# Reordering of the routing stages in the software-pipelined first phase, on the tensor, scalar and vector engines

A Trainium2 kernel in raw Bass, reviewed for correctness before it was run.

## The reference

~~~python
import numpy as np
import jax
import jax.numpy as jnp
def _softmax(x, axis=-1):
    return jax.nn.softmax(x, axis=axis)
def _gelu(x):
    return jax.nn.gelu(x, approximate=True)
def _silu(x):
    return jax.nn.silu(x)
def _sigmoid(x):
    return jax.nn.sigmoid(x)
def _layernorm(x, axis=-1, eps=1e-05):
    m = jnp.mean(x, axis=axis, keepdims=True)
    v = jnp.var(x, axis=axis, keepdims=True)
    return (x - m) / jnp.sqrt(v + eps)
def _scatter_add(tgt, idx, src, axis=0):
    return tgt.at[idx].add(src)
def _segment_sum(src, seg, n):
    return jax.ops.segment_sum(src, seg, n)
kernel_name = 'mk_seq_postln_d1_jaxref_r8_f89119'
def setup_inputs(seed: int=0):
    np.random.seed(seed)
    _w = jnp.asarray
    def _L0_attn_setup():
        import jax, jax.numpy as jnp
        import numpy as np
        from jax import lax
        B, T, D, H, K = (4, 256, 128, 512, 3)
        EPS = 1e-06
        def _rmsnorm(z, w):
            return z * lax.rsqrt(jnp.mean(z * z, axis=-1, keepdims=True) + EPS) * w
        key = jax.random.key(seed)
        ks = jax.random.split(key, 12)
        return {'x': jax.random.normal(ks[0], (B, T, D), jnp.float32), 'norm_w': jnp.ones((D,), jnp.float32), 'conv_w': jax.random.normal(ks[1], (D, 1, K), jnp.float32) * 0.1, 'conv_b': jax.random.normal(ks[2], (D,), jnp.float32) * 0.01, 'a': jnp.tanh(jax.random.normal(ks[3], (D,), jnp.float32)), 'b': jax.random.normal(ks[4], (D,), jnp.float32), 'mlp_norm_w': jnp.ones((D,), jnp.float32), 'w_gate': jax.random.normal(ks[5], (D, H), jnp.float32) * D ** (-0.5), 'b_gate': jnp.zeros((H,), jnp.float32), 'w_up': jax.random.normal(ks[6], (D, H), jnp.float32) * D ** (-0.5), 'b_up': jnp.zeros((H,), jnp.float32), 'w_down': jax.random.normal(ks[7], (H, D), jnp.float32) * H ** (-0.5), 'b_down': jnp.zeros((D,), jnp.float32)}
    _L0_attn_in = _L0_attn_setup()
    def _L0_ffn_setup():
        import jax, jax.numpy as jnp
        import numpy as np
        H = 128
        I = 88
        E = 64
        TOP_K = 8
        NG = 8
        TOPK_GROUP = 4
        N_SHARED = 2
        ROUTED_SCALE = 2.5
        S_I = I * N_SHARED
        def _route(x, gate_w, gate_bias):
            T = x.shape[0]
            logits = x @ gate_w.T
            scores = jax.nn.sigmoid(logits)
            scores_for_choice = scores + gate_bias[None, :]
            grp = scores_for_choice.reshape(T, NG, E // NG)
            group_scores = jnp.sum(jax.lax.top_k(grp, 2)[0], axis=-1)
            _, gidx = jax.lax.top_k(group_scores, TOPK_GROUP)
            gmask = jnp.zeros((T, NG), dtype=scores.dtype).at[jnp.arange(T)[:, None], gidx].set(1.0)
            emask = jnp.repeat(gmask, E // NG, axis=1)
            masked = jnp.where(emask > 0, scores_for_choice, 0.0)
            _, topk_idx = jax.lax.top_k(masked, TOP_K)
            topk_w = jnp.take_along_axis(scores, topk_idx, axis=1)
            topk_w = topk_w / (jnp.sum(topk_w, axis=-1, keepdims=True) + 1e-20)
            topk_w = topk_w * ROUTED_SCALE
            rw = jnp.zeros((T, E), dtype=scores.dtype).at[jnp.arange(T)[:, None], topk_idx].add(topk_w)
            return rw
        def _mlp(x, gw, uw, dw):
            return jax.nn.silu(x @ gw.T) * (x @ uw.T) @ dw.T
        key = jax.random.key(seed)
        ks = jax.random.split(key, 10)
        sc = 0.02
        return {'hidden_states': jax.random.normal(ks[0], (1, 128, H), dtype=jnp.float32), 'gate_w': sc * jax.random.normal(ks[1], (E, H), dtype=jnp.float32), 'gate_bias': sc * jax.random.normal(ks[2], (E,), dtype=jnp.float32), 'Wg': sc * jax.random.normal(ks[3], (E, I, H), dtype=jnp.float32), 'Wu': sc * jax.random.normal(ks[4], (E, I, H), dtype=jnp.float32), 'Wd': sc * jax.random.normal(ks[5], (E, H, I), dtype=jnp.float32), 'Sg': sc * jax.random.normal(ks[6], (S_I, H), dtype=jnp.float32), 'Su': sc * jax.random.normal(ks[7], (S_I, H), dtype=jnp.float32), 'Sd': sc * jax.random.normal(ks[8], (H, S_I), dtype=jnp.float32)}
    _L0_ffn_in = _L0_ffn_setup()
    _d = {'L0_attn_x': _L0_attn_in['x'], 'L0_attn_norm_w': _L0_attn_in['norm_w'], 'L0_attn_conv_w': _L0_attn_in['conv_w'], 'L0_attn_conv_b': _L0_attn_in['conv_b'], 'L0_attn_a': _L0_attn_in['a'], 'L0_attn_b': _L0_attn_in['b'], 'L0_attn_mlp_norm_w': _L0_attn_in['mlp_norm_w'], 'L0_attn_w_gate': _L0_attn_in['w_gate'], 'L0_attn_b_gate': _L0_attn_in['b_gate'], 'L0_attn_w_up': _L0_attn_in['w_up'], 'L0_attn_b_up': _L0_attn_in['b_up'], 'L0_attn_w_down': _L0_attn_in['w_down'], 'L0_attn_b_down': _L0_attn_in['b_down'], 'L0_ffn_gate_w': _L0_ffn_in['gate_w'], 'L0_ffn_gate_bias': _L0_ffn_in['gate_bias'], 'L0_ffn_Wg': _L0_ffn_in['Wg'], 'L0_ffn_Wu': _L0_ffn_in['Wu'], 'L0_ffn_Wd': _L0_ffn_in['Wd'], 'L0_ffn_Sg': _L0_ffn_in['Sg'], 'L0_ffn_Su': _L0_ffn_in['Su'], 'L0_ffn_Sd': _L0_ffn_in['Sd']}
    _x0 = _d['L0_attn_x']
    _d['L0_attn_x'] = jax.random.normal(jax.random.fold_in(jax.random.key(seed), 1), (4, 1024, 128), dtype=_x0.dtype)
    del _x0
    return _d
def reference(L0_attn_x, L0_attn_norm_w, L0_attn_conv_w, L0_attn_conv_b, L0_attn_a, L0_attn_b, L0_attn_mlp_norm_w, L0_attn_w_gate, L0_attn_b_gate, L0_attn_w_up, L0_attn_b_up, L0_attn_w_down, L0_attn_b_down, L0_ffn_gate_w, L0_ffn_gate_bias, L0_ffn_Wg, L0_ffn_Wu, L0_ffn_Wd, L0_ffn_Sg, L0_ffn_Su, L0_ffn_Sd):
    def _L0_attn_ref(x, norm_w, conv_w, conv_b, a, b, mlp_norm_w, w_gate, b_gate, w_up, b_up, w_down, b_down):
        import jax, jax.numpy as jnp
        import numpy as np
        from jax import lax
        B, T, D, H, K = (4, 256, 128, 512, 3)
        EPS = 1e-06
        def _rmsnorm(z, w):
            return z * lax.rsqrt(jnp.mean(z * z, axis=-1, keepdims=True) + EPS) * w
        y = _rmsnorm(x, norm_w)
        y_conv = lax.conv_general_dilated(y.transpose(0, 2, 1), conv_w, window_strides=(1,), padding=[(K // 2, K // 2)], dimension_numbers=('NCH', 'OIH', 'NCH'), feature_group_count=D) + conv_b[None, :, None]
        y_conv = y_conv.transpose(0, 2, 1)
        s = jnp.tanh(a)
        by = b * y
        def step(h, by_t):
            h = s * h + by_t
            return (h, h)
        _, y_ssm = lax.scan(step, jnp.zeros((x.shape[0], x.shape[2]), x.dtype), by.transpose(1, 0, 2))
        y_ssm = y_ssm.transpose(1, 0, 2)
        x = x + y_conv + y_ssm
        z = _rmsnorm(x, mlp_norm_w)
        h = jax.nn.silu(z @ w_gate + b_gate) * (z @ w_up + b_up)
        return x + h @ w_down + b_down
    def _L0_ffn_ref(hidden_states, gate_w, gate_bias, Wg, Wu, Wd, Sg, Su, Sd):
        import jax, jax.numpy as jnp
        import numpy as np
        H = 128
        I = 88
        E = 64
        TOP_K = 8
        NG = 8
        TOPK_GROUP = 4
        N_SHARED = 2
        ROUTED_SCALE = 2.5
        S_I = I * N_SHARED
        def _route(x, gate_w, gate_bias):
            T = x.shape[0]
            logits = x @ gate_w.T
            scores = jax.nn.sigmoid(logits)
            scores_for_choice = scores + gate_bias[None, :]
            grp = scores_for_choice.reshape(T, NG, E // NG)
            group_scores = jnp.sum(jax.lax.top_k(grp, 2)[0], axis=-1)
            _, gidx = jax.lax.top_k(group_scores, TOPK_GROUP)
            gmask = jnp.zeros((T, NG), dtype=scores.dtype).at[jnp.arange(T)[:, None], gidx].set(1.0)
            emask = jnp.repeat(gmask, E // NG, axis=1)
            masked = jnp.where(emask > 0, scores_for_choice, 0.0)
            _, topk_idx = jax.lax.top_k(masked, TOP_K)
            topk_w = jnp.take_along_axis(scores, topk_idx, axis=1)
            topk_w = topk_w / (jnp.sum(topk_w, axis=-1, keepdims=True) + 1e-20)
            topk_w = topk_w * ROUTED_SCALE
            rw = jnp.zeros((T, E), dtype=scores.dtype).at[jnp.arange(T)[:, None], topk_idx].add(topk_w)
            return rw
        def _mlp(x, gw, uw, dw):
            return jax.nn.silu(x @ gw.T) * (x @ uw.T) @ dw.T
        B, S, _ = hidden_states.shape
        x = hidden_states.reshape(B * S, H)
        rw = _route(x, gate_w, gate_bias)
        expert_out = jax.vmap(lambda gw_, uw_, dw_: _mlp(x, gw_, uw_, dw_))(Wg, Wu, Wd)
        routed = jnp.einsum('eth,te->th', expert_out, rw)
        shared = _mlp(x, Sg, Su, Sd)
        out = (routed + shared).reshape(B, S, H)
        return out
    x = L0_attn_x
    x = _layernorm(x + _L0_attn_ref(x, L0_attn_norm_w, L0_attn_conv_w, L0_attn_conv_b, L0_attn_a, L0_attn_b, L0_attn_mlp_norm_w, L0_attn_w_gate, L0_attn_b_gate, L0_attn_w_up, L0_attn_b_up, L0_attn_w_down, L0_attn_b_down), axis=-1)
    x = _layernorm(x + _L0_ffn_ref(x, L0_ffn_gate_w, L0_ffn_gate_bias, L0_ffn_Wg, L0_ffn_Wu, L0_ffn_Wd, L0_ffn_Sg, L0_ffn_Su, L0_ffn_Sd), axis=-1)
    return x
_drawn_inputs = setup_inputs
def setup_inputs(seed=0):
    import zlib
    import numpy as np
    out = dict(_drawn_inputs(seed))
    spreads = {'L0_attn_norm_w': (1.0, 0.2),
     'L0_attn_mlp_norm_w': (1.0, 0.2),
     'L0_attn_b_gate': (0.0, 0.302),
     'L0_attn_b_up': (0.0, 0.294),
     'L0_attn_b_down': (0.0, 0.1)}
    factors = {'L0_attn_conv_b': 8.0,
     'L0_ffn_gate_w': 8.0,
     'L0_ffn_gate_bias': 8.0,
     'L0_ffn_Wg': 8.0,
     'L0_ffn_Wu': 8.0,
     'L0_ffn_Wd': 8.0,
     'L0_ffn_Sg': 8.0,
     'L0_ffn_Su': 8.0,
     'L0_ffn_Sd': 8.0}
    for name, (base, spread) in spreads.items():
        noise = np.random.default_rng([zlib.crc32(name.encode()), seed]).standard_normal(out[name].shape)
        drawn = base * np.exp(spread * noise) if base else spread * noise
        out[name] = jnp.asarray(drawn.astype(out[name].dtype))
    for name, factor in factors.items():
        out[name] = (out[name] * factor).astype(out[name].dtype)
    return out
~~~

## The kernel before

This version passed the check below.

Parts that the change does not touch are left out, as marked.

~~~python
from contextlib import ExitStack
import concourse.bass as bass
from concourse import mybir
F32 = mybir.dt.float32
BF16 = mybir.dt.bfloat16
I32 = mybir.dt.int32
U32 = mybir.dt.uint32
ALU = mybir.AluOpType
ACT = mybir.ActivationFunctionType
AX_X = mybir.AxisListType.X
P = 128
NB = 4
T = 1024
NT = NB * T // P
C = 512
CT = C // P
NC = NB * T // C
SC = T // C
HID = 512
NM = HID // P
E = 64
I = 88
K = 8
NG = 8
EG = E // NG
TOPG = 4
SJ = 2
ROUTED_SCALE = 2.5
RMS_EPS = 1e-6
LN_EPS = 1e-5
BIG = 1e30
GONE = -3e38
BATCHES = (3, 3, 2)
NBAT = len(BATCHES)
FIRST = [sum(BATCHES[:b]) for b in range(NBAT + 1)]
LAST = [f - 1 for f in FIRST[1:]]
ET = [n * CT * K + E for n in BATCHES]
ET0 = [sum(ET[:b]) for b in range(NBAT + 1)]
QUAD = 4
NQ = ET0[-1] // QUAD
Q0 = [e // QUAD for e in ET0]
UN = 4
SUM_AT = (15, 18, 21, 24, 26)
WT = 2
WT0 = NT - WT * (SUM_AT[0] - 1)
FILL_PARTS = 4
V_NORM, V_CW, V_CB, V_A, V_B, V_MN, V_BG, V_BU = 0, 1, 4, 5, 6, 7, 8, 8 + NM
NV = 8 + 2 * NM
M_LG, M_SS, M_YB = 0, 256, 264
H_RANK, H_CNT, H_END, H_START = 0, 256, 257, 320
GROUPS = ((0, 2), (2, 4), (4, NC))
def group_of(c):
    return max(g for g, (lo, hi) in enumerate(GROUPS) if lo <= c)
def batch_of(c):
    return max(b for b in range(NBAT) if FIRST[b] <= c)
def build(nc, x, vecs, w_gate, w_up, w_down, b_down, gate_wT, gate_bias, wgu, wd, sgu, sd, out, xs, os):
    with ExitStack() as ctx:
        def sb(name, shape, dt=F32):
            return ctx.enter_context(nc.sbuf_tensor(name, shape, dt))
        def psum(name, shape, dt=F32):
            return ctx.enter_context(nc.psum_tensor(name, shape, dt))
        def sem(name):
            return ctx.enter_context(nc.semaphore(name))
# ... lines 64 to 152 left out
        GU = psum("GU", [P, 4, 512])
        XT = psum("XT", [P, 512])
        HT = psum("HT", [P, 512])
        OT = psum("OT", [P, 512])
        MI = psum("MI", [P, 512])
# ... lines 158 to 162 left out
        s_zero = sem("s_zero")
        d_fill = [sem(f"d_fill{b}") for b in range(NBAT)]
        s_const = sem("s_const")
        s_cdve = sem("s_cdve")
# ... lines 167 to 213 left out
        s_wk = sem("s_wk")
        d_scat = [sem(f"d_scat{b}") for b in range(NBAT)]
        d_ld = [sem(f"d_ld{r}") for r in range(4)]
        d_st = [sem(f"d_st{r}") for r in range(4)]
# ... lines 218 to 246 left out
        def _(sp):
# ... lines 248 to 271 left out
            sp.dma_start(wd_sb[:, :], wd).then_inc(s_expw, 16)
            for b in range(1, NBAT):
                fill(b, FILL_PARTS)
            def load(b, q, u):
# ... lines 276 to 281 left out
            def load_next(q):
                if q + 4 < NQ:
                    b = max(i for i in range(NBAT) if Q0[i] <= q + 4)
                    if q + 4 == Q0[b]:
                        sp.wait_ge(d_scat[b], 16 * BATCHES[b] * CT * K)
                    sp.wait_ge(p_tx, q + 1)
                    load(b, q + 4 - Q0[b], q)
            def store_last(q):
                if q >= 3:
                    b = max(i for i in range(NBAT) if Q0[i] <= q - 3)
                    store(b, q - 3 - Q0[b], q + 1)
            sp.wait_ge(s_res, NC)
            sp.wait_ge(d_scat[0], 16 * BATCHES[0] * CT * K)
            for q in range(4):
                load(0, q, q)
            for b in range(NBAT):
                for q in range(Q0[b], Q0[b] + 4):
                    load_next(q)
# ... lines 300 to 315 left out
        def _(pool):
# ... lines 317 to 334 left out
            for c in range(NC):
                pool.wait_ge(d_x[c], 16)
                g.tensor_tensor(x1r[:, span(c), :], x_all[:, span(c), :],
                                bdown_sb[:, :].unsqueeze(1).to_broadcast([P, CT, P]), ALU.add).then_inc(s_xb, 1)
            for b in range(NBAT):
                pool.wait_ge(s_x1r, FIRST[b + 1])
                pool.wait_ge(s_slot, b + 1)
# ... lines 342 to 348 left out
            for c in range(NC):
                b = batch_of(c)
                if c == FIRST[b]:
                    for r in range(4):
# ... lines 353 to 356 left out
                    for k in range(K):
                        g.indirect_dma_start(
                            out=gbuf[:, c % 2, i, k, :], out_offset=None, in_=os[b],
                            in_offset=bass.IndirectOffsetOnAxis(ap=slots[:, t * K + k:t * K + k + 1], axis=0)
                        ).then_inc(d_gat[c], 16)
        @block.tensor
        def _(pe):
            mm = nc.tensor.matmul
            tr = nc.tensor.transpose
            def transpose_x(k):
                pe.wait_ge(d_x[k], 16)
                if k >= 3:
                    pe.wait_ge(s_res, k - 2)
                elif k:
                    pe.wait_ge(s_xT, k)
                for i, t in enumerate(tiles(k)):
                    ins = tr(XT[:, i * P:(i + 1) * P], x_all[:, t, :], ident[:, :])
                ins.then_inc(p_xT, 1)
            def spread(c):
                pe.wait_ge(s_diag, c + 1)
                if c >= 2:
                    pe.wait_ge(s_sh, SJ * (c - 2) + 1)
                elif c:
                    pe.wait_ge(s_h, NM * c - 1)
                mm(GU[:, 0, :], ones[:, :], diag, start=True, stop=True).then_inc(p_rs, 1)
            def transpose_y(k):
                pe.wait_ge(s_yr, k + 1)
                if k >= 2:
                    pe.wait_ge(s_v, k - 1)
                elif k:
                    pe.wait_ge(s_yT, k)
                for i in range(CT):
                    ins = tr(OT[:, i * P:(i + 1) * P], yr[:, i * P:(i + 1) * P], ident[:, :])
                ins.then_inc(p_yT, 1)
            def neighbour(k):
                if k < NC and k % SC < SC - 1:
                    pe.wait_ge(s_ycol, k // SC + 1)
                    mm(MI[:, M_YB:M_YB + 1], x_all[:, (k + 1) * CT, :], ycol[:, :], start=True,
                       stop=True).then_inc(p_yb, 1)
            def square_sums(k):
                pe.wait_ge(s_sq2, k + 1)
                for i in range(CT):
                    ins = mm(MI[:, M_SS + i:M_SS + i + 1], x2q[:, i * P:(i + 1) * P], ones[:, 0:1], start=True,
                             stop=True)
                ins.then_inc(p_ss2, 1)
            def mlp_block(c, m):
                pe.wait_ge(s_z, c + 1)
                if m >= 2:
                    pe.wait_ge(s_h, NM * c + m - 1)
                elif m and c >= 2:
                    pe.wait_ge(s_sh, SJ * (c - 1))
                mm(GU[:, 2 * (m % 2), :], wgate_sb[:, m * P:(m + 1) * P], zT, start=True, stop=True)
                if m == 1 and c:
                    logits(c - 1)
                mm(GU[:, 2 * (m % 2) + 1, :], wup_sb[:, m * P:(m + 1) * P], zT, start=True, stop=True).then_inc(p_gu, 1)
            def mlp_base(c):
                if c + 1 < NC:
                    pe.wait_ge(s_yT, c + 2)
                else:
                    pe.wait_ge(s_v, c)
                for i in range(CT):
                    tok = slice(i * P, (i + 1) * P)
                    mm(OT[:, tok], x2T[:, c % 2, tok], ident[:, :], start=(i == 0), stop=False, skip_group_check=True)
            def mlp_down(c, m):
                pe.wait_ge(s_h, NM * c + m + 1)
                for i in range(CT):
                    tok = slice(i * P, (i + 1) * P)
                    ins = mm(OT[:, tok], h_sb[:, m, tok], wdown_sb[:, m, :], start=False, stop=(m == NM - 1),
                             skip_group_check=True)
                if m == NM - 1:
                    ins.then_inc(p_dn, 1)
            def transpose_x1(c, k):
                pe.wait_ge(s_x1r, c + 1)
                if k < NC:
                    pe.wait_ge(s_xT, k + 1)
                else:
                    pe.wait_ge(s_res, c)
                for i, t in enumerate(tiles(c)):
                    ins = tr(XT[:, i * P:(i + 1) * P], x1r[:, t, :], ident[:, :])
                ins.then_inc(p_x1, 1)
            def logits(c):
                pe.wait_ge(s_x1T, c + 1)
                for i in range(CT):
                    ins = mm(MI[:, M_LG + i * E:M_LG + (i + 1) * E], x1T[:, i * P:(i + 1) * P], gatew_sb[:, :],
                             start=True, stop=True)
                ins.then_inc(p_lg, 1)
            def ranks(c):
                b = batch_of(c)
                pe.wait_ge(s_sel, c + 1)
                if c:
                    pe.wait_ge(s_key, c)
                if b and c == FIRST[b]:
                    pe.wait_ge(s_woff, b)
                for f in range(FIRST[b], c):
                    for t in range(f % 4 * CT, (f % 4 + 1) * CT):
                        mm(HT[:, 0:CT * E], ones_bf[:, :], sel[:, t, :].unsqueeze(1).to_broadcast([P, CT, E]),
                           start=(f == FIRST[b] and t % CT == 0), stop=False, skip_group_check=True)
                for i in range(CT - 1):
                    n = CT - 1 - i
                    mm(HT[:, (i + 1) * E:CT * E], ones_bf[:, :],
                       sel[:, c % 4 * CT + i, :].unsqueeze(1).to_broadcast([P, n, E]),
                       start=(c == FIRST[b] and i == 0), stop=False, skip_group_check=True)
                ins = mm(HT[:, 0:CT * E], before_bf[:, :], flat(sel[:, ring(c), :]), start=False, stop=True,
                         skip_group_check=True)
                if c in LAST:
                    n = BATCHES[b] * CT
                    for i in range(n):
                        t = (FIRST[b] * CT + i) % (4 * CT)
                        ins = mm(HT[0:E, H_CNT:H_CNT + 1], sel[:, t, :], ones_bf[:, 0:1], start=(i == 0),
                                 stop=(i == n - 1), skip_group_check=True)
                ins.then_inc(p_rank, 1)
            def starts(b):
                pe.wait_ge(s_nt, b + 1)
                mm(HT[:, H_START:H_START + E], ntile_bf[:, :].to_broadcast([E, P]), before_bf[0:E, 0:E], start=True,
                   stop=True)
                mm(HT[0:E, H_END:H_END + 1], before_bf[0:E, 0:E], ntile_bf[:, :], start=True, stop=False)
                mm(HT[0:E, H_END:H_END + 1], ident_bf[:, :], ntile_bf[:, :], start=False,
                   stop=True).then_inc(p_start, 1)
            def tile_experts(b):
                pe.wait_ge(s_ended, b + 1)
                mm(HT[0:1, 0:ET[b]], ones_bf[0:E, 0:1], ended[:, 0:ET[b]], start=True,
                   stop=True).then_inc(p_erow, 1)
            def shared_block(c, j, k):
                if k - 1 < NC:
                    pe.wait_ge(s_h, NM * (k - 1) + 3 + j)
                else:
                    pe.wait_ge(s_sh, SJ * (c - 1) + j + 1)
                mm(GU[0:I, 2 * j, :], sgu_sb[:, 0, j, :], x1T, start=True, stop=True)
                mm(GU[0:I, 2 * j + 1, :], sgu_sb[:, 1, j, :], x1T, start=True, stop=True).then_inc(p_sh, 1)
            def shared_down(c):
                pe.wait_ge(s_sh, SJ * (c + 1))
                for i in range(CT):
                    tok = slice(i * P, (i + 1) * P)
                    for j in range(SJ):
                        ins = mm(XT[:, tok], hs[0:I, j, tok], sd_sb[:, j, :], start=(j == 0), stop=(j == SJ - 1))
                ins.then_inc(p_sd, 1)
            def step(k):
                front, mlp, route = k < NC, 0 <= k - 1 < NC, k >= 2
                c = k - 2
                if k == 0:
                    transpose_y(1)
                if k == 1:
                    pe.wait_ge(s_mlpw, 48)
                if k == 2:
                    pe.wait_ge(s_shw, 64)
                if c - 1 in LAST:
                    starts(batch_of(c - 1))
                if mlp:
                    mlp_block(k - 1, 0)
                if route:
                    transpose_x1(c, k)
                if mlp:
                    mlp_block(k - 1, 1)
                elif route:
                    logits(c)
                if c - 1 in LAST:
                    tile_experts(batch_of(c - 1))
                if mlp:
                    mlp_block(k - 1, 2)
                if front:
                    square_sums(k)
                neighbour(k + 1)
                if mlp:
                    mlp_block(k - 1, 3)
                    mlp_base(k - 1)
                if route:
                    shared_block(c, 0, k)
                    shared_block(c, 1, k)
                if mlp:
                    for m in range(NM):
                        mlp_down(k - 1, m)
                if front:
                    spread(k)
                if k and k + 1 < NC:
                    transpose_y(k + 1)
                if route:
                    shared_down(c)
                if k + 1 < NC:
                    transpose_x(k + 1)
                if route:
                    ranks(c)
            pe.wait_ge(s_const, 2)
            transpose_x(0)
            neighbour(0)
            transpose_y(0)
            for k in range(NC + 2):
                step(k)
            starts(NBAT - 1)
            tile_experts(NBAT - 1)
            def weight_starts(q, which, size):
                return nc.values_load_multi_w_load_instructions(
                    woff[0:1, which, bass.ds(q * QUAD, QUAD)], engines=[mybir.EngineType.PE],
                    min_val=0, max_val=(E - 1) * size,
                    skip_runtime_bounds_check_because="expert numbers are clamped to E - 1")[1]
            def is_at_least(q, n):
                return not isinstance(q, int) or q >= n
            def tr_x(q, u):
                pe.wait_ge(d_ld[u % 4], (q // 4 + 1) * 16 if isinstance(q, int) else (q - u) * 4 + 16 * (u // 4 + 1))
                if is_at_least(q, 1):
                    pe.wait_ge(s_xg, q)
                for i in range(QUAD):
                    ins = tr(XT[:, i * P:(i + 1) * P], xl[:, u % 4, i * P:(i + 1) * P], ident[:, :])
                ins.then_inc(p_tx, 1)
            def gate_up(q, u):
                at = weight_starts(q, 0, 2 * I)
                if isinstance(q, int) and q == NQ - 1:
                    pe.wait_ge(s_xg, NQ)
                for i in range(QUAD):
                    r = u % 2
                    ins = mm(GU[:, 2 * r + i // 2, (i % 2) * 2 * I:(i % 2 + 1) * 2 * I], xg[:, r, i * P:(i + 1) * P],
                             wgu_sb[:, bass.ds(at[i], 2 * I)], start=True, stop=True)
                ins.then_inc(p_eg, 1)
            def tr_h(q, u):
                pe.wait_ge(s_eh, q + 1)
                if is_at_least(q, 1):
                    pe.wait_ge(s_ht, q)
                for i in range(QUAD):
                    ins = tr(HT[0:I, i * P:(i + 1) * P], eh[:, u % 2, i * I:(i + 1) * I], ident[:, :])
                ins.then_inc(p_th, 1)
            def down(q, u):
                at = weight_starts(q, 1, P)
                if isinstance(q, int) and q == NQ - 1:
                    pe.wait_ge(s_ht, NQ)
                if is_at_least(q, 1):
                    pe.wait_ge(s_eo, q)
                for i in range(QUAD):
                    ins = mm(OT[:, i * P:(i + 1) * P], hT[0:I, u % 2, i * P:(i + 1) * P],
                             wd_sb[:, bass.ds(at[i], P)], start=True, stop=True)
                ins.then_inc(p_eo, 1)
            def quad(q, u):
                if not (isinstance(q, int) and q + 2 >= NQ):
                    tr_x(q + 2, u + 2)
                if not (isinstance(q, int) and q + 1 >= NQ):
                    gate_up(q + 1, u + 1)
                tr_h(q, u)
                if not (isinstance(q, int) and q == 0):
                    down(q - 1, u + 3)
            pe.wait_ge(s_res, NC)
            pe.wait_ge(s_woff, NBAT)
            pe.wait_ge(s_expw, 32)
            tr_x(0, 0)
# ... lines 598 to 608 left out
        def _(act):
# ... lines 610 to 641 left out
            def neighbour(k):
                if k < NC and k % SC < SC - 1:
                    if k:
                        act.wait_ge(p_yb, k // SC)
# ... lines 646 to 664 left out
            def take_x(k):
                act.wait_ge(p_xT, k + 1)
                if k >= 2:
                    act.wait_ge(p_dn, k - 1)
                f(x2T[:, k % 2, :], XT[:, :], ACT.Identity, bias=vec[:, V_CB:V_CB + 1]).then_inc(s_xT, 1)
            def silu(c, m):
                n = NM * c + m
                act.wait_ge(p_gu, n + 1)
                if m >= 2:
                    act.wait_ge(s_h, n - 1)
                elif c >= 2:
                    act.wait_ge(s_sh, SJ * (c - 2) + m + 1)
                f(sil[:, m % 2, :], GU[:, 2 * (m % 2), :], ACT.Silu, bias=vec[:, V_BG + m:V_BG + m + 1]).then_inc(s_sil, 1)
            def take_x1(c):
                act.wait_ge(p_x1, c + 1)
                if c:
                    act.wait_ge(p_sh, SJ * c)
                f(x1T, XT[:, :], ACT.Copy).then_inc(s_x1T, 1)
            def squares(k):
                act.wait_ge(s_x2, k + 1)
                f(x2q, x2T[:, k % 2, :], ACT.Square).then_inc(s_sq2, 1)
            def scores(c):
                act.wait_ge(p_lg, c + 1)
                if c:
                    act.wait_ge(s_sel, c)
                f(flat(score), MI[:, M_LG:M_LG + CT * E], ACT.Sigmoid).then_inc(s_sc, 1)
            def shared_silu(c, j, k):
                n = SJ * c + j
                act.wait_ge(p_sh, n + 1)
                if k - 1 < NC:
                    act.wait_ge(s_h, NM * (k - 1) + 3 + j)
                else:
                    act.wait_ge(s_sh, SJ * (c - 1) + j + 1)
                f(sil[0:I, j, :], GU[0:I, 2 * j, :], ACT.Silu).then_inc(s_ssil, 1)
            row_squares(0)
            row_squares(1)
            root_x(0)
            norm_x(0)
            neighbour(0)
            take_y(0)
            take_x(0)
            norm_x(1)
            row_squares(2)
            take_y(1)
            row_squares(3)
            for k in range(NC + 2):
                front, mlp, route = k < NC, 0 <= k - 1 < NC, k >= 2
                if route:
                    root_v(k - 2)
                    norm_v(k - 2)
                if front and k:
                    take_x(k)
                if route:
                    nc.scalar.preload_act_table(ACT.Sigmoid)
                    take_x1(k - 2)
                    scores(k - 2)
                if k == 1:
                    for c in range(4, NC):
                        row_squares(c)
                if mlp:
                    silu(k - 1, 0)
                    silu(k - 1, 1)
                if front:
                    squares(k)
                neighbour(k + 1)
                if mlp:
                    silu(k - 1, 2)
                    silu(k - 1, 3)
                if route:
                    shared_silu(k - 2, 0, k)
                    shared_silu(k - 2, 1, k)
                nc.scalar.preload_act_table(ACT.Sqrt)
                if front:
                    root_x2(k)
                if k < 2:
                    root_x(k + 1)
                if k and k + 1 < NC:
                    norm_x(k + 1)
                    take_y(k + 1)
            def is_at_least(q, n):
                return not isinstance(q, int) or q >= n
            def take_x(q, u):
                act.wait_ge(p_tx, q + 1)
                if is_at_least(q, 2):
                    act.wait_ge(p_eg, q - 1)
                f(xg[:, u % 2, :], XT[:, :], ACT.Copy).then_inc(s_xg, 1)
            def expert_silu(q, u):
                r = u % 2
                act.wait_ge(p_eg, q + 1)
                if is_at_least(q, 2):
                    act.wait_ge(s_eh, q - 1)
                f(eg[:, r, :].rearrange("p (a t c) -> p a t c", a=2, t=2),
                  GU[:, 2 * r:2 * r + 2, 0:4 * I].rearrange("p a (t c) -> p a t c", c=2 * I)[:, :, :, 0:I],
                  ACT.Silu).then_inc(s_eg, 1)
            def take_out(q, u):
                act.wait_ge(p_eo, q + 1)
                if not isinstance(q, int):
                    act.wait_ge(d_st[u % 4], (q - u) * 4 + 16 * (u // 4))
                elif q >= 4:
                    act.wait_ge(d_st[u % 4], 16 * (q // 4))
                f(ol[:, u % 4, :], OT[:, :], ACT.Copy).then_inc(s_eo, 1)
            def quad(q, u):
                if not (isinstance(q, int) and q + 2 >= NQ):
                    take_x(q + 2, u + 2)
                if not (isinstance(q, int) and q + 1 >= NQ):
                    expert_silu(q + 1, u + 1)
                if not (isinstance(q, int) and q == 0):
                    take_out(q - 1, u - 1)
            act.wait_ge(s_res, NC)
            for b in range(NBAT):
                act.wait_ge(d_fill[b], 16 * FILL_PARTS)
            nc.scalar.preload_act_table(ACT.Silu)
            take_x(0, 0)
            take_x(1, 1)
            expert_silu(0, 0)
            for q in range(UN):
                quad(q, q)
            with act.Fori(1, NQ // UN - 1) as i:
# ... lines 783 to 791 left out
        def _(dve):
# ... lines 793 to 827 left out
            def ssm(k):
# ... lines 829 to 834 left out
                else:
                    v.tensor_tensor_scan(scan[:, r, :], bc(tanh_a[:, 0:1], P, C), yT[:, r, 1:C + 1], 0.0,
                                         ALU.mult, ALU.add)
            def conv(k):
                r = k % 2
                dve.wait_ge(s_xT, k + 1)
# ... lines 841 to 843 left out
                v.scalar_tensor_tensor(out=x2T[:, r, :], in0=scan[:, r, :], scalar=vc(V_B), in1=x2T[:, r, :],
                                       op0=ALU.mult, op1=ALU.add).then_inc(s_x2, 1)
            def hidden(c, m):
                n = NM * c + m
                dve.wait_ge(s_sil, n + 1)
# ... lines 849 to 878 left out
            def compare_groups():
# ... lines 880 to 885 left out
                then(v.tensor_tensor(ta5, ta5, bc(lower_g[:, :, :].unsqueeze(1), P, CT, NG, NG), ALU.mult))
            def mask_groups():
                n = CT * NG
                then(v.tensor_tensor(ta4, ta4, tb4, ALU.add))
# ... lines 890 to 892 left out
                then(v.tensor_scalar(choice, choice, 0.0, None, ALU.add))
            def choose(c):
                for i in range(CT):
                    ins = v.max(top[:, i, :], choice[:, i, :])
# ... lines 897 to 901 left out
                if c >= 4:
                    dve.wait_ge(p_rank, c)
                then(v.tensor_scalar(sel[:, ring(c), :], tab_a, GONE, None, ALU.is_equal))
                v.tensor_tensor(tab_b, sel[:, ring(c), :], score, ALU.mult).then_inc(s_sel, 1)
            def weigh(c):
                dve.wait_ge(s_sel, c + 1)
                then(v.tensor_reduce(wsum[:, 0, :], tab_b, AX_X, ALU.add))
                then(v.tensor_scalar(wsum[:, 0, :], wsum[:, 0, :], 1e-20, None, ALU.add))
                then(v.reciprocal(wsum[:, 1, :], wsum[:, 0, :]))
                then(v.tensor_scalar(wsum[:, 1, :], wsum[:, 1, :], ROUTED_SCALE, None, ALU.mult))
                v.tensor_tensor(rw[:, span(c), :], tab_b, bc(wsum[:, 1, :].unsqueeze(2), P, CT, E), ALU.mult)
            def take_ranks(c):
                dve.wait_ge(p_rank, c + 1)
                v.scalar_tensor_tensor(out=flat(key[:, span(c), :]), in0=HT[:, 0:CT * E], scalar=1.0,
                                       in1=flat(sel[:, ring(c), :]), op0=ALU.add, op1=ALU.mult).then_inc(s_key, 1)
            def count_tiles(b):
                then(v.tensor_scalar(ntile_i[:, 0:1], HT[0:E, H_CNT:H_CNT + 1], float(P - 1), None, ALU.add))
                then(v.tensor_scalar(ntile_i[:, 1:2], ntile_i[:, 0:1], P.bit_length() - 1, None,
                                     ALU.logical_shift_right))
                v.tensor_copy(ntile_bf[:, :], ntile_i[:, 1:2]).then_inc(s_nt, 1)
            def assign_slots(b):
                dve.wait_ge(p_start, b + 1)
                v.tensor_copy(tile_end[:, :], HT[0:E, H_END:H_END + 1])
                then(v.tensor_scalar(start[:, :], HT[:, H_START:H_START + E], float(P), None, ALU.mult))
                for c in range(FIRST[b], FIRST[b + 1]):
                    then(v.tensor_tensor(tab_a, sel[:, ring(c), :], bc(start[:, :].unsqueeze(1), P, CT, E), ALU.mult))
                    then(v.tensor_tensor(key[:, span(c), :], key[:, span(c), :], tab_a, ALU.add))
                    for t in tiles(c):
                        ins = v.max(keys[:, t, :], key[:, t, :])
                then(ins)
                lo, hi = FIRST[b] * CT, FIRST[b + 1] * CT
                v.tensor_scalar(slots[:, lo * K:hi * K], flat(keys[:, lo:hi, :]), -1.0, None,
                                ALU.add).then_inc(s_slot, 1)
                v.tensor_scalar(ended[:, 0:ET[b]], iota_f[:, 0:ET[b]], tile_end[:, 0:1], None,
                                ALU.is_ge).then_inc(s_ended, 1)
            def weight_columns(b):
                dve.wait_ge(p_erow, b + 1)
                row = HT[0:1, 0:ET[b]]
                v.tensor_scalar(woff[0:1, 0, ET0[b]:ET0[b + 1]], row, float(E - 1), float(2 * I), ALU.min, ALU.mult)
                v.tensor_scalar(woff[0:1, 1, ET0[b]:ET0[b + 1]], row, float(E - 1), float(P), ALU.min,
                                ALU.mult).then_inc(s_woff, 1)
            def shared_hidden(c, j):
                dve.wait_ge(s_ssil, SJ * c + j + 1)
                if c:
                    dve.wait_ge(p_sd, c)
                v.tensor_tensor(hs[0:I, j, :], GU[0:I, 2 * j + 1, :], sil[0:I, j, :], ALU.mult).then_inc(s_sh, 1)
            def shared_out(c):
                dve.wait_ge(p_sd, c + 1)
                v.tensor_tensor(flat(x_all[:, span(c), :]), XT[:, :], flat(x1r[:, span(c), :]),
                                ALU.add).then_inc(s_res, 1)
            dve.wait_ge(s_cact, 1)
            inverse_x(0)
            for k in range(NC + 2):
                front, mlp, route = k < NC, 0 <= k - 1 < NC, k >= 2
                c = k - 2
                if route:
                    inverse_v(c)
                if c >= 1:
                    shared_out(c - 1)
                if front:
                    ssm(k)
                if c >= 1:
                    take_ranks(c - 1)
                if c - 1 in LAST:
                    count_tiles(batch_of(c - 1))
                    assign_slots(batch_of(c - 1))
                if front:
                    conv(k)
                if c - 1 in LAST:
                    weight_columns(batch_of(c - 1))
                if route:
                    group_sums(c)
                if mlp:
                    hidden(k - 1, 0)
                if route:
                    group_seconds()
                if mlp:
                    hidden(k - 1, 1)
                if route:
                    compare_groups()
                if mlp:
                    hidden(k - 1, 2)
                if route:
                    mask_groups()
                if mlp:
                    hidden(k - 1, 3)
                if route:
                    choose(c)
                    shared_hidden(c, 0)
                    shared_hidden(c, 1)
                if front:
                    diagonal(k)
                if k < 2:
                    inverse_x(k + 1)
                if route:
                    weigh(c)
                if mlp:
                    mlp_out(k - 1)
                if front:
                    norm2(k)
            shared_out(NC - 1)
            take_ranks(NC - 1)
            count_tiles(NBAT - 1)
            assign_slots(NBAT - 1)
            weight_columns(NBAT - 1)
            def is_at_least(q, n):
                return not isinstance(q, int) or q >= n
            def mul_h(q, u):
                r = u % 2
                dve.wait_ge(s_eg, q + 1)
                if is_at_least(q, 2):
                    dve.wait_ge(p_th, q - 1)
                v.tensor_tensor(
                    eh[:, r, :].rearrange("p (a t c) -> p a t c", a=2, t=2),
                    GU[:, 2 * r:2 * r + 2, 0:4 * I].rearrange("p a (t c) -> p a t c", c=2 * I)[:, :, :, I:2 * I],
                    eg[:, r, :].rearrange("p (a t c) -> p a t c", a=2, t=2), ALU.mult).then_inc(s_eh, 1)
            def take_h(q, u):
                dve.wait_ge(p_th, q + 1)
                if is_at_least(q, 2):
                    dve.wait_ge(p_eo, q - 1)
                v.tensor_copy(hT[0:I, u % 2, :], HT[0:I, :]).then_inc(s_ht, 1)
            def quad(q, u):
                if not (isinstance(q, int) and q + 1 >= NQ):
                    mul_h(q + 1, u + 1)
                take_h(q, u)
            wt3 = wtab[:, :].rearrange("p (k e) -> p k e", e=E)
            def slot_weights(t, n):
                one = bass.ds(t, 1)
                v.tensor_tensor(wt3, bc(key[:, one, :], P, K, E),
                                bc(keys[:, one, :].rearrange("p a k -> p k a"), P, K, E),
                                ALU.is_equal).then_inc(s_wk, 1)
                dve.wait_ge(s_wk, n + 1)
                v.tensor_tensor(wt3, wt3, bc(rw[:, one, :], P, K, E), ALU.mult).then_inc(s_wk, 1)
                dve.wait_ge(s_wk, n + 2)
                v.tensor_reduce(wk[:, bass.ds(t * K, K)], wt3, AX_X, ALU.add).then_inc(s_wk, 1)
                dve.wait_ge(s_wk, n + 3)
            def add_row(t, k):
                c, i = t // CT, t % CT
                v.scalar_tensor_tensor(
                    out=x_all[:, t, :], in0=gbuf[:, c % 2, i, k, :], scalar=wk[:, t * K + k:t * K + k + 1],
                    in1=x_all[:, t, :], op0=ALU.mult, op1=ALU.add).then_inc(s_acc, 1)
            def add_round(c, k):
                if k == 0:
                    dve.wait_ge(d_gat[c], 16 * CT * K)
                else:
                    dve.wait_ge(s_acc, CT * K * c + CT * k)
                for t in tiles(c):
                    add_row(t, k)
            def last_norm(c):
                dve.wait_ge(s_acc, CT * K * (c + 1))
                for i, t in enumerate(tiles(c)):
                    ins = v.bn_stats(cst[:, i, :], x_all[:, t, :])
                then(ins)
                for i, t in enumerate(tiles(c)):
                    ins = v.bn_aggr(cmv[:, t, :], cst[:, i, :])
                ins.then_inc(s_cmv, 1)
                dve.wait_ge(s_csd, c + 1)
# ... lines 1059 to 1074 left out
            for c, turn in enumerate(SUM_AT):
                for k in range(K):
                    quad(turn * UN + k, turn * UN + k)
                    add_round(c, k)
                if c + 1 < len(SUM_AT) and turn + 2 < SUM_AT[c + 1]:
                    with dve.Fori(turn + 2, SUM_AT[c + 1]) as i:
                        for u in range(UN):
# ... lines 1082 to 1088 left out
def kernel(**inputs):
# ... lines 1090 to 1113 left out
    aps = {n: nc.dram_tensor(n + "_dram", v.shape, mybir.dt.from_np(v.dtype), kind="ExternalInput").ap()
           for n, v in ins.items()}
    out = nc.dram_tensor("out_dram", (NB, T, P), F32, kind="ExternalOutput").ap()
    xs = [nc.dram_tensor(f"xs{b}_dram", (ET[b] * P, P), F32, kind="Internal").ap() for b in range(NBAT)]
    os = [nc.dram_tensor(f"os{b}_dram", (ET[b] * P, P), F32, kind="Internal").ap() for b in range(NBAT)]
# ... lines 1119 to 1122 left out
~~~

## The change

The change takes the router's serial chain off the critical path of the attention/MLP pipeline. Expert choice, ranking and weighting of a chunk move into the next step. The transpose of the normalised chunk goes to the head of the tensor engine's step, and the sigmoid moves behind the first two SiLUs and the squares. One extra trip (`NC + 3`) drains the routing tail that used to be written out after the loop, and explicit table preloads group the activations.

~~~diff
--- before.py
+++ after.py
@@ -405,10 +405,8 @@
                     pe.wait_ge(s_h, NM * c + m - 1)
                 elif m and c >= 2:
                     pe.wait_ge(s_sh, SJ * (c - 1))
                 mm(GU[:, 2 * (m % 2), :], wgate_sb[:, m * P:(m + 1) * P], zT, start=True, stop=True)
-                if m == 1 and c:
-                    logits(c - 1)
                 mm(GU[:, 2 * (m % 2) + 1, :], wup_sb[:, m * P:(m + 1) * P], zT, start=True, stop=True).then_inc(p_gu, 1)
             def mlp_base(c):
                 if c + 1 < NC:
                     pe.wait_ge(s_yT, c + 2)
@@ -490,30 +488,29 @@
                     for j in range(SJ):
                         ins = mm(XT[:, tok], hs[0:I, j, tok], sd_sb[:, j, :], start=(j == 0), stop=(j == SJ - 1))
                 ins.then_inc(p_sd, 1)
             def step(k):
-                front, mlp, route = k < NC, 0 <= k - 1 < NC, k >= 2
+                front, mlp, route = k < NC, 0 <= k - 1 < NC, 2 <= k < NC + 2
                 c = k - 2
                 if k == 0:
                     transpose_y(1)
                 if k == 1:
                     pe.wait_ge(s_mlpw, 48)
                 if k == 2:
                     pe.wait_ge(s_shw, 64)
+                if route:
+                    transpose_x1(c, k)
+                if mlp:
+                    mlp_block(k - 1, 0)
+                    mlp_block(k - 1, 1)
+                if route:
+                    logits(c)
+                if c >= 1:
+                    ranks(c - 1)
+                if mlp:
+                    mlp_block(k - 1, 2)
                 if c - 1 in LAST:
                     starts(batch_of(c - 1))
-                if mlp:
-                    mlp_block(k - 1, 0)
-                if route:
-                    transpose_x1(c, k)
-                if mlp:
-                    mlp_block(k - 1, 1)
-                elif route:
-                    logits(c)
-                if c - 1 in LAST:
-                    tile_experts(batch_of(c - 1))
-                if mlp:
-                    mlp_block(k - 1, 2)
                 if front:
                     square_sums(k)
                 neighbour(k + 1)
                 if mlp:
@@ -524,26 +521,24 @@
                     shared_block(c, 1, k)
                 if mlp:
                     for m in range(NM):
                         mlp_down(k - 1, m)
+                if c - 1 in LAST:
+                    tile_experts(batch_of(c - 1))
                 if front:
                     spread(k)
                 if k and k + 1 < NC:
                     transpose_y(k + 1)
                 if route:
                     shared_down(c)
                 if k + 1 < NC:
                     transpose_x(k + 1)
-                if route:
-                    ranks(c)
             pe.wait_ge(s_const, 2)
             transpose_x(0)
             neighbour(0)
             transpose_y(0)
-            for k in range(NC + 2):
+            for k in range(NC + 3):
                 step(k)
-            starts(NBAT - 1)
-            tile_experts(NBAT - 1)
             def weight_starts(q, which, size):
                 return nc.values_load_multi_w_load_instructions(
                     woff[0:1, which, bass.ds(q * QUAD, QUAD)], engines=[mybir.EngineType.PE],
                     min_val=0, max_val=(E - 1) * size,
@@ -713,12 +708,12 @@
                     root_v(k - 2)
                     norm_v(k - 2)
                 if front and k:
                     take_x(k)
-                if route:
-                    nc.scalar.preload_act_table(ACT.Sigmoid)
+                if mlp:
+                    nc.scalar.preload_act_table(ACT.Silu)
+                if route:
                     take_x1(k - 2)
-                    scores(k - 2)
                 if k == 1:
                     for c in range(4, NC):
                         row_squares(c)
                 if mlp:
@@ -726,8 +721,12 @@
                     silu(k - 1, 1)
                 if front:
                     squares(k)
                 neighbour(k + 1)
+                if route:
+                    nc.scalar.preload_act_table(ACT.Sigmoid)
+                    scores(k - 2)
+                    nc.scalar.preload_act_table(ACT.Silu)
                 if mlp:
                     silu(k - 1, 2)
                     silu(k - 1, 3)
                 if route:
@@ -950,61 +949,56 @@
                 v.tensor_tensor(flat(x_all[:, span(c), :]), XT[:, :], flat(x1r[:, span(c), :]),
                                 ALU.add).then_inc(s_res, 1)
             dve.wait_ge(s_cact, 1)
             inverse_x(0)
-            for k in range(NC + 2):
-                front, mlp, route = k < NC, 0 <= k - 1 < NC, k >= 2
+            for k in range(NC + 3):
+                front, mlp, route = k < NC, 0 <= k - 1 < NC, 2 <= k < NC + 2
                 c = k - 2
                 if route:
                     inverse_v(c)
                 if c >= 1:
                     shared_out(c - 1)
                 if front:
                     ssm(k)
                 if c >= 1:
+                    choose(c - 1)
+                if front:
+                    conv(k)
+                if mlp:
+                    hidden(k - 1, 0)
+                    hidden(k - 1, 1)
+                if c >= 1:
                     take_ranks(c - 1)
                 if c - 1 in LAST:
                     count_tiles(batch_of(c - 1))
+                if c >= 1:
+                    weigh(c - 1)
+                if c - 1 in LAST:
                     assign_slots(batch_of(c - 1))
-                if front:
-                    conv(k)
-                if c - 1 in LAST:
-                    weight_columns(batch_of(c - 1))
                 if route:
                     group_sums(c)
                 if mlp:
-                    hidden(k - 1, 0)
+                    hidden(k - 1, 2)
                 if route:
                     group_seconds()
                 if mlp:
-                    hidden(k - 1, 1)
+                    hidden(k - 1, 3)
                 if route:
                     compare_groups()
-                if mlp:
-                    hidden(k - 1, 2)
-                if route:
-                    mask_groups()
-                if mlp:
-                    hidden(k - 1, 3)
-                if route:
-                    choose(c)
                     shared_hidden(c, 0)
                     shared_hidden(c, 1)
                 if front:
                     diagonal(k)
                 if k < 2:
                     inverse_x(k + 1)
                 if route:
-                    weigh(c)
+                    mask_groups()
                 if mlp:
                     mlp_out(k - 1)
                 if front:
                     norm2(k)
-            shared_out(NC - 1)
-            take_ranks(NC - 1)
-            count_tiles(NBAT - 1)
-            assign_slots(NBAT - 1)
-            weight_columns(NBAT - 1)
+                if c - 1 in LAST:
+                    weight_columns(batch_of(c - 1))
             def is_at_least(q, n):
                 return not isinstance(q, int) or q >= n
             def mul_h(q, u):
                 r = u % 2
~~~

## The check

The check is the build for the chip, then a run in the instruction-level simulator with its race detector on. The run must end, and the outputs must be finite and agree with the reference within bounds. The ways it can end:

A. it passes
B. a data race: two accesses to the same memory (SBUF, PSUM or DRAM) that nothing orders, a PSUM bank conflict among them
C. a semaphore race: a wait that different increments can meet, or an increment or clear that is not ordered with a wait and can change what the wait sees
D. deadlock or hang: instructions wait on each other for ever, whether the build finds the cycle, the simulator stops, or the run times out
E. NaN or inf turns up in an output or on the way
F. wrong values: finite, but they differ from the reference by more than the check allows
G. a read of memory that was never written or still holds another tile's data, or an access out of bounds
H. the build refuses the kernel: no space, an operand or instruction that the hardware rules do not allow, or a check of the builder such as low-precision accumulation
I. the chip stops the program with an error

## The review, before the run

Constants: NC = 8, CT = 4, NM = 4, SJ = 2, LAST = [2, 5, 7], c = k − 2.

**Trip counts (safe).** With `range(NC + 3)`, `c >= 1` gives c − 1 = 0..7. So `choose`, `ranks`, `take_ranks`, `weigh` and `shared_out` each run eight times. `c - 1 in LAST` is true at k = 5, 8 and 10, so `starts`, `tile_experts`, `assign_slots` and `weight_columns` run three times. `route` is capped at k = 9, which matches ACT's `range(NC + 2)`.

**Deadlock (none found).**
- `transpose_x1(c, k)` needs `s_x1r` and `s_xT`, which ACT and DVE supply at the head of step k without any PE work of step k.
- `ranks(c-1)` needs `s_sel` from `choose(c-1)`, which precedes `conv(k)` on DVE.
- `assign_slots` needs `p_start`. PE reaches `starts` after `mlp_block(k-1, 2)`, which needs only `hidden(k-1, 0)`, and that is earlier on DVE.
- `tile_experts` precedes `spread` on PE, and `weight_columns` follows `norm2` on DVE, so there is no cycle.

**HT (safe).** `ranks` waits on `s_key`, and at a batch's first chunk on `s_woff`. `starts` waits on `s_nt`, which follows the reads in `take_ranks` and `count_tiles`. `tile_experts` waits on `s_ended`.

**XT, OT and GU (safe).** `logits` waits on `s_x1T` before `shared_down` rewrites XT. `transpose_x` waits on `s_res`. The `s_h` and `s_sh` waits for GU are unchanged. No other OT write falls between `mlp_base` and `mlp_down`.

**SBUF routing tables (safe as far as shown).**
- `score` is rewritten by `scores(c)` after `s_sel >= c`, that is, after `choose(c-1)`.
- `tab_b` stays intact from `choose(c-1)` to `weigh(c-1)`, and `assign_slots` touches only `tab_a`.
- `choice` must now survive from `mask_groups` to the next step's `choose`. The visible code does not overwrite it, though its allocation is not shown.
- The `sel` ring of four still outlives batches of three.

**MI (least trusted).** This is one 2 KiB bank holding three things: logits in columns 0–255 (`M_LG`), square sums in 256–259 (`M_SS`) and the neighbour column at 264 (`M_YB`). PE writes all three, and ACT reads the logits in `scores(c)`.

Before the change, ACT ran `scores(c)` and only later `squares(k)`. PE's `pe.wait_ge(s_sq2, k + 1)` in `square_sums` therefore also proved that the sigmoid's read of MI had ended. That ordering was implicit and depended on ACT program order.

After the change, ACT runs `squares(k)`, `neighbour(k+1)`, the Sigmoid preload, then `scores(c)`. `s_sq2` now rises before the read starts. What PE waits for between `logits(c)` and `square_sums(k)`:
- `ranks(c-1)`: `s_sel >= c`, `s_key >= c-1` and sometimes `s_woff`, all from earlier chunks.
- `mlp_block(k-1, 2)`: `s_h`, one increment past 4(k−1), from `hidden(k-1, 0)`, which depends on `silu(k-1, 0)` before `scores(c)`.
- `starts`: `s_nt`, which comes before `group_sums(c)`.

None of these depends on `scores(c)`. In the other direction, `scores(c)` waits only for `p_lg` and `s_sel`, not `p_ss2`.

So for k = 2..7 the PE writes `MI[:, M_SS + i]` are unordered with ACT's read of `MI[:, M_LG:M_LG + CT * E]`. For k = 3 and 5 the `M_YB` write is unordered with it too. Step 2, `square_sums(2)` against `scores(0)`, is the first case.

The columns are disjoint, so no byte is lost in a plain memory model. The bank and all four partition quadrants are shared, however. The Trainium skill's PSUM page says a TensorE write and a ScalarE access to one bank and quadrant collide even at disjoint columns, and that ordering must be by bank. Overlap in time is plausible: one table load separates `squares` from `scores`, while PE may still be in `mlp_block(k-1, 2)` or the four square-sum matmuls.

**Numerics and tables (safe).** The arithmetic is the same, and Silu and Sigmoid are each preloaded before use.

The remaining doubt is whether the detector judges PSUM by bank or by byte.

Chances: A 0.17, B 0.71, C 0.02, D 0.03, E 0.01, F 0.03, G 0.01, H 0.01, I 0.01.

Forecast: B.

## The result

The version failed with a data race.

~~~text
PsumBankConflict: PSUM bank conflict (core 0): PE WRITE(MI) and the earlier Activation READ(MI) both use PSUM bank 7, partitions 0-31, and nothing orders them: the earlier instruction is Activation instruction #76 and engine PE is only synchronized with Activation instructions through #75. Two engines may not access one 2048-byte PSUM bank within the same 32-partition quadrant at the same time, reads included and whether or not their bytes overlap (here partitions 0-127 on Activation and 0-127 on PE): the bank is one single-ported RAM per partition and the hardware does not arbitrate. On trn2 the NEFF runs to completion and NRT reports TRAINIUM_NC_ERROR_TYPE_PSUM_COLLISION (NRT_EXEC_COMPLETED_WITH_ERR, code 1004), a colliding read can return corrupted data and a colliding Activation or DVE write is mostly dropped; measured for every pairing of a PE write, an Activation read or write and a DVE read or write in one block, clean across quadrants and across banks. Order the two with a semaphore wait, or put them on different banks. (neuron-cc's scheduler fences such pairs, in a pass concourse does not run; Tile serializes the accesses to each PSUM bank.)
Prior Instruction I-3980 : ACT Activation wait:S[p_lg]>=1 out=[dt.float32@arena_set+10244:[[12288, 128], [1, 256]]] in=[dt.float32@MI_set:[[512, 128], [1, 256]], 0, 1, 0] func=ActivationFunctionType.Sigmoid  update:S[s_sc]++1
Current Instruction I-2209 :  PE Matmult wait:S[s_sq2]>=3 out=[dt.float32@MI_set+256:[[512, 128], [1, 1]]] in=[dt.float32@ones_set:[[128, 128], [1, 1]], dt.float32@arena_set+3588:[[12288, 128], [1, 128]]] start_tensor_calc=True stop_tensor_calc=True tile_size=(128, 128) tile_position=(0, 0) 
~~~

## The repair

A later version passed the same check. Against the failing version:

~~~diff
--- before.py
+++ after.py
@@ -385,22 +385,26 @@
                     pe.wait_ge(s_v, k - 1)
                 elif k:
                     pe.wait_ge(s_yT, k)
                 for i in range(CT):
                     ins = tr(OT[:, i * P:(i + 1) * P], yr[:, i * P:(i + 1) * P], ident[:, :])
                 ins.then_inc(p_yT, 1)
             def neighbour(k):
                 if k < NC and k % SC < SC - 1:
                     pe.wait_ge(s_ycol, k // SC + 1)
+                    if k >= 3:
+                        pe.wait_ge(s_sc, k - 2)
                     mm(MI[:, M_YB:M_YB + 1], x_all[:, (k + 1) * CT, :], ycol[:, :], start=True,
                        stop=True).then_inc(p_yb, 1)
             def square_sums(k):
                 pe.wait_ge(s_sq2, k + 1)
+                if k >= 2:
+                    pe.wait_ge(s_sc, k - 1)
                 for i in range(CT):
                     ins = mm(MI[:, M_SS + i:M_SS + i + 1], x2q[:, i * P:(i + 1) * P], ones[:, 0:1], start=True,
                              stop=True)
                 ins.then_inc(p_ss2, 1)
             def mlp_block(c, m):
                 pe.wait_ge(s_z, c + 1)
                 if m >= 2:
                     pe.wait_ge(s_h, NM * c + m - 1)
                 elif m and c >= 2:
@@ -504,23 +508,24 @@
                     mlp_block(k - 1, 1)
                 if route:
                     logits(c)
                 if c >= 1:
                     ranks(c - 1)
                 if mlp:
                     mlp_block(k - 1, 2)
                 if c - 1 in LAST:
                     starts(batch_of(c - 1))
+                if mlp:
+                    mlp_block(k - 1, 3)
+                neighbour(k + 1)
                 if front:
                     square_sums(k)
-                neighbour(k + 1)
                 if mlp:
-                    mlp_block(k - 1, 3)
                     mlp_base(k - 1)
                 if route:
                     shared_block(c, 0, k)
                     shared_block(c, 1, k)
                 if mlp:
                     for m in range(NM):
                         mlp_down(k - 1, m)
                 if c - 1 in LAST:
                     tile_experts(batch_of(c - 1))
~~~

## Which parts matter

Each of these was run through the same check:

- only the part of the repair at lines 394 to 394 (from `mm(MI[:, M_YB:M_YB + 1], x_all[:, (k + 1) * CT, :], ycol[:, :], start=`) of the failing version: failed with a data race, as before
- only the part of the repair at lines 398 to 398 (from `for i in range(CT):`) of the failing version: passed the check
- only the part of the repair at lines 513 to 517 (from `if front:`) of the failing version: failed with a data race, as before

## Why

The fault lies in where `scores` and `squares` stand in the activation engine's program, together with the one wait that guards the tensor engine's write of the square sums.

MI is a single PSUM bank. It holds the logits from column `M_LG` = 0 (256 columns) and the square sums from `M_SS` = 256. The tool's operands match this. The Sigmoid reads 256 elements from offset 0 and waits for `p_lg` >= 1, so it is `scores(0)`. The matmul writes at `MI_set+256` and waits for `s_sq2` >= 3, so it is the first matmul of `square_sums(2)`. Both belong to step k = 2, where c = 0.

Before the change, activation issued `scores(k - 2)` and then `squares(k)`. The wait `pe.wait_ge(s_sq2, k + 1)` therefore also covered the earlier Sigmoid, although `s_sq2` was meant for `x2q`. No wait on `s_sc` was needed on the tensor engine.

The change moves `scores(k - 2)` behind `squares(k)` and `neighbour(k + 1)`. Now `s_sq2` reaches 3 before the Sigmoid's turn comes.

The tensor engine's other waits between `logits(0)` and `square_sums(2)` do not help:
- `ranks` is not called at k = 2, because c = 0.
- `starts` is not called either.
- `mlp_block(1, 2)` waits for `s_z` >= 2, as `mlp_block(1, 0)` did before `logits(0)`, and for `s_h` >= 5. The latter comes from `hidden(1, 0)`, hence from `silu(1, 0)`, which is ahead of `scores(0)`.

So the tensor engine knows of activation instructions through #75, and the Sigmoid is #76.

The curing lines are the two in `square_sums`: `if k >= 2:` and `pe.wait_ge(s_sc, k - 1)`. `s_sc` is incremented by the Sigmoid itself, so the count k − 1 means that `scores(k - 2)` has finished its read. That is a real order, not a silenced report. The run with only this part passed.

The wait added to `neighbour` fails alone. In the failing version `square_sums(k)` stands ahead of `neighbour(k + 1)`, so the reported matmul is still unguarded. At step 2 the call is also empty: `neighbour(3)` is skipped, because 3 % SC = 1 with SC = 2. The calls that write MI inside the affected steps are `neighbour(4)` at k = 3 and `neighbour(6)` at k = 5. With the `square_sums` wait alone they inherit the order, since they follow `square_sums` in the tensor engine's program.

The move of `mlp_block(k - 1, 3)` and `neighbour(k + 1)` ahead of `square_sums` also fails alone. `mlp_block(1, 3)` waits for `s_h` >= 6, from `hidden(1, 1)` and `silu(1, 1)`, still ahead of `scores(0)`. The move has no part in the cure. It lets the tensor engine issue the last block's matmuls before it waits for the Sigmoid, which is a matter of time only.

The move does make the `neighbour` wait needed in the full repair, because `neighbour(4)` and `neighbour(6)` then run ahead of the guarded `square_sums`. The full repair without that wait was not run.

The evidence leaves some things open. The report names only the step 2 pair. That steps 3 to 7 and the neighbour columns were unordered too follows from the code, not from a message. The two failing part runs are given without their text, so that they stopped at the same pair is an inference.

## On a chip

Harm on a chip is possible. The Trainium skill's PSUM page reports that a TensorE write and a ScalarE read in one bank and quadrant collide even at disjoint columns, with status 1004 and mostly wrong data for the reader, which here would be the logits behind the expert choice. Whether the two overlap in time on a real run is not shown.

## The review in hindsight

The review was right, and it named the exact pair. The deciding step was to ask what `pe.wait_ge(s_sq2, k + 1)` had proved beyond its own buffer: "That ordering was implicit and depended on ACT program order." It then listed the other waits between `logits(c)` and `square_sums(k)`, leaving out only `mlp_block`'s wait on `s_z`, which `mlp_block(k - 1, 0)` had already met, and showed that none rests on `scores(c)`. It also picked out "Step 2, `square_sums(2)` against `scores(0)`, is the first case", which is the pair in the tool's message.

Its closing doubt, whether the detector judges by bank or by byte, is answered by the message: "reads included and whether or not their bytes overlap".

Its wider claim, that the writes at k = 2..7 and the neighbour column at k = 3 and 5 are unordered too, is consistent with the code. No run reports those pairs separately.

## What to carry to other kernels

When an instruction is moved later within one engine's program, list every semaphore incremented after it in the old order and before it in the new one. Each wait on such a semaphore may have been guarding the moved instruction's operands as well.

In PSUM, do that check by bank and quadrant rather than by column, because disjoint columns of one bank still conflict within a quadrant. The cure here was a wait on the semaphore that the moved instruction itself increments, placed before the other engine's next write to that bank after the write that the moved instruction reads; later writes on that engine inherit it only while they stay behind it.
